# A change to a kernel

A Trainium2 kernel in raw Bass. Each change is traced through the code before it is run; then its result is given, and at the end why.

## The inputs

From the reference program:

~~~python
kernel_name = 'mk_decoder_preln_d1_seqx_r4_f1fa40'
~~~

The reference program's inputs, by name, type and shape:

~~~text
x: float32 [8, 256, 512]
ctx_2048: float32 [8, 256, 512]
mask_Bx1x2048_fk1: float32 [8, 1, 512]
L0_attn_W_qkv: float32 [8192, 512]
L0_attn_W_z: float32 [4096, 512]
L0_attn_W_b: float32 [32, 512]
L0_attn_W_a: float32 [32, 512]
L0_attn_conv_w: float32 [8192, 1, 4]
L0_attn_dt_bias: float32 [32]
L0_attn_A_log: float32 [32]
L0_attn_norm_w: float32 [128]
L0_attn_W_out: float32 [512, 4096]
L0_xattn_Wq: float32 [256, 256]
L0_xattn_bq: float32 [256]
L0_xattn_Wk: float32 [256, 256]
L0_xattn_bk: float32 [256]
L0_xattn_Wv: float32 [256, 256]
L0_xattn_bv: float32 [256]
L0_ffn_W1: float32 [2048, 512]
L0_ffn_W2: float32 [512, 2048]
L0_ffn_W3: float32 [2048, 512]
~~~

## The kernel

This version passes the check below. Parts that the changes do not touch are left out, as marked.

~~~python
from contextlib import ExitStack
import numpy as np
import concourse.bass as bass
from concourse import mybir
F32 = mybir.dt.float32
F32R = mybir.dt.float32r
F16 = mybir.dt.float16
ALU = mybir.AluOpType
ACT = mybir.ActivationFunctionType
AX_X = mybir.AxisListType.X
P = 128
BATCH, SEQ, HID = 8, 256, 512
TILES = BATCH * SEQ // P
TOK = BATCH * SEQ
KT = HID // P
HK, PV, TAPS = 16, 2, 4
NV = HK * PV
CHUNKS = 2 + 2 * PV
WIN = 512
NSEC = TOK // WIN
PIECES = CHUNKS + PV
RING = 2
LEVELS = 7
TRI = SEQ + P
# ... lines 25 to 36 left out
        self.sem, self.n = sem, per_round
    def wait(self, eng, rnd, idx):
        if isinstance(rnd, Section):
            eng.wait_ge(self.sem, rnd.head * (NSEC * self.n) + (rnd.k * self.n + idx + 1))
        else:
            eng.wait_ge(self.sem, rnd * self.n + (idx + 1))
    def wait_before(self, eng, rnd):
        if isinstance(rnd, Section):
            if not rnd.is_first():
                self.wait(eng, rnd + -1, self.n - 1)
        elif not isinstance(rnd, int) or rnd > 0:
            eng.wait_ge(self.sem, rnd * self.n)
class Memory:
    def __init__(self, nc, ctx):
        self.nc, self.ctx = nc, ctx
    def sb(self, name, shape, dt=F32):
        return self.ctx.enter_context(self.nc.sbuf_tensor(name, shape, dt))
    def ps(self, name, shape=(P, 512), dt=F32):
        return self.ctx.enter_context(self.nc.psum_tensor(name, list(shape), dt))
    def sem(self, name):
        return self.nc.alloc_semaphore(name)
    def event(self, name, per_round=1):
        return Event(self.sem(name), per_round)
def layernorm_transposed(nc, tag, x_all, cols, xh, xl, load=None):
    with ExitStack() as ctx:
# ... lines 62 to 67 left out
        bank = [m.ps(f"{tag}bank{i}") for i in range(4)]
        loaded = m.sem(tag + "loaded")
# ... lines 70 to 127 left out
        def _(pe):
            def four(r):
                for u in range(4):
# ... lines 131 to 134 left out
                    for k in range(KT):
                        t = pe.transpose(bank[u][:, k * P:(k + 1) * P], xn[u][:, k * P:(k + 1) * P], cols["ident"])
                    t.then_inc(turned, 1)
# ... lines 138 to 144 stand in the diff
        wh = m.sb("wab_hi", [P, KT, 2 * NV], F32R)
        wl = m.sb("wab_lo", [P, KT, 2 * NV], F32R)
        g = m.sb("gate_raw", [P, TILES, 2 * NV])
        u = m.sb("gate_u", [P, TILES, NV])
        v = m.sb("gate_v", [P, TILES, NV])
        eb = m.sb("gate_eb", [P, TILES, NV])
# ... lines 151 to 165 stand in the diff
            for w in range(NSEC):
# ... lines 167 to 175 left out
            for i in range(TILES):
# ... lines 177 to 182 stand in the diff
            dve.tensor_copy(wh[:, :, :], w[:, :, :]).then_inc(split, 1)
            dve.wait_ge(split, 1)
            dve.tensor_tensor(wl[:, :, :], w[:, :, :], wh[:, :, :].bitcast(F32), ALU.subtract).then_inc(split, 1)
            dve.wait_ge(copied, 2)
            bias = gate_const[:, 0, :].unsqueeze(1).to_broadcast([P, TILES, NV])
            dve.tensor_tensor(u[:, :, :], g[:, :, NV:], bias, ALU.add).then_inc(step, 1)
            dve.wait_ge(step, 1)
# ... lines 190 to 203 left out
        def _(act):
# ... lines 205 to 208 left out
            for j in range(2):
                act.wait_ge(turned, 8 * (j + 1))
                act.activation(g[:, j * 8:(j + 1) * 8, :], bank[j][:, :].rearrange("p (i h) -> p i h", i=8),
                               ACT.Copy).then_inc(copied, 1)
            act.wait_ge(copied, 2)
            act.activation(eb[:, :, :], g[:, :, 0:NV], ACT.Exp, scale=-1.0).then_inc(astep, 1)
            act.activation(ea[:, :], gate_const[:, 1, :], ACT.Exp).then_inc(astep, 1)
            act.wait_ge(step, 3)
# ... lines 217 to 223 stand in the diff
        WC = KT * P
        KEY, QUERY, VALUE, GATE = 0, 1, 2, 2 + PV
# ... lines 226 to 232 left out
        ez = [m.sb(f"exp_z{p}", [P, WIN]) for p in range(PV)]
        sz = [m.sb(f"silu_z{p}", [P, WIN]) for p in range(PV)]
        ksq = m.sb("square", [P, WIN])
        krn = m.sb("rnorm", [P, WIN])
        kn = m.sb("k_normed", [P, WIN])
        v_t = m.sb("v_tok", [P, 2, NM * P])
# ... lines 239 to 247 stand in the diff
        H = W // 2
# ... lines 249 to 251 left out
        u_f = m.sb("u_final", [P, 2, NM * P], F32R)
# ... lines 253 to 261 stand in the diff
        gat = [krn, ksq]
        pj = [m.ps(f"pj{i}") for i in range(2)]
        xp = [m.ps(f"xp{i}") for i in range(2)]
        tp, up = m.ps("tp"), m.ps("up")
        ms = [m.ps(f"ms{i}") for i in range(2)]
        tu_bank = (tp, ms[1])
# ... lines 268 to 276 stand in the diff
            E[name] = m.event("e_" + name, n)
# ... lines 278 to 289 stand in the diff
            b = 1 << lv
            return ap.rearrange("p (n r) -> p n r", r=2 * b)[:, :, odd * b:(odd + 1) * b]
        def half_pair(c, lv):
            b, at = 1 << lv, pair[c]
# ... lines 294 to 318 left out
            pe.matmul(ms[0][:, :], ones, ksq[:, :], start=True, stop=True).then_inc(E["kssp"].sem, 1)
        def pe_kq(pe, t, i):
            if i == 0:
                E["kn"].wait(pe, t, 0)
                E["cv"].wait(pe, t, QUERY * 3 + 2)
            if i == 3:
                E["km"].wait(pe, t, 0)
            bank = (ms[0], ms[1], up, ms[0])[i]
            right, o = (kn, cv[QUERY])[i % 2], (i // 2) * SEQ
            pe.matmul(bank[:, 0:SEQ], kn[:, o:o + P], right[:, o:o + SEQ], start=True, stop=False,
# ... lines 329 to 346 stand in the diff
            E["zc"].wait_before(pe, s)
            for q in range(NM):
                o = (q // PV) * SEQ + c * P
                mm = pe.transpose(pj[c][:, mat(q)], cv[VALUE + q % PV][:, o:o + P], ident)
            mm.then_inc(E["vt"].sem, 1)
# ... lines 352 to 358 stand in the diff
                E["ghi"].wait(pe, s, 1)
                E["glo"].wait(pe, s, 1)
                w_split.wait(pe, hk, 2 * PIECES - 1)
# ... lines 362 to 366 left out
            for p in range(PV):
                for a, b in ((g_hi, wo_hi), (g_hi, wo_lo), (g_lo, wo_hi)):
                    mm = pe.matmul(pj[i % 2][:, :], a[p][:, i * P:(i + 1) * P], b[:, p, :], start=(n == 0),
                                   stop=(n == 3 * PV - 1))
                    n += 1
# ... lines 372 to 379 stand in the diff
                mm = pe.matmul(tu_bank[c][:, mat(q)], u_i[c][:, mat(q)], ident16, start=(q == 0),
                               stop=(q == NM - 1), skip_group_check=True)
            mm.then_inc(E["t0"].sem, 1)
# ... lines 383 to 389 left out
            mm.then_inc(E["xp"].sem, 1)
# ... lines 391 to 405 left out
        def pe_group(pe, bank, left, right, event):
            for q in range(NM):
                mm = pe.matmul(bank[:, mat(q)], left(q), right[:, mat(q)], start=(q == 0), stop=(q == NM - 1),
                               skip_group_check=True)
            mm.then_inc(E[event].sem, 1)
        def pe_section(pe, s, bp, hk, prev, nxt):
            def proj(j, half):
                if j >= GATE:
                    pe_project(pe, s, bp, j, hk, s, half)
                elif nxt:
                    pe_project(pe, s + 1, nxt[1], j, nxt[0], s, half)
# ... lines 417 to 423 left out
            pe_first(pe, s, 1, prev)
# ... lines 425 to 432 stand in the diff
                                                          ("vc", s, 0)) for k in range(2))
# ... lines 434 to 441 left out
            E["uc"].wait(pe, s, 0)
            E["vr"].wait(pe, s, 0)
            pe_group(pe, xp[0], lambda q: u_f[:, 0, mat(q)], v_r, "d0p")
            if nxt:
# ... lines 446 to 477 stand in the diff
                    o = bl * SEQ
                    pe.matmul(xp[p][:, o:o + SEQ], delta[0][:, mat(q)], b_t[:, q, 0:SEQ],
                              start=(bl == 0), stop=False, skip_group_check=True)
# ... lines 481 to 489 stand in the diff
                for half in range(2):
                    pe_project(pe, first, 0, j, 0, None, half)
            pe_norms(pe, first)
# ... lines 493 to 500 stand in the diff
            for i in range(4):
# ... lines 502 to 516 left out
        def act_gate(act, s, p):
            E["pz"].wait(act, s, p)
            E["sz"].wait_before(act, s)
            act.activation(ez[p][:, :], pj[p][:, :], ACT.Exp, scale=-1.0).then_inc(E["ez"].sem, 1)
            E["g2"].wait_before(act, s)
            act.activation(sz[p][:, :], pj[p][:, :], ACT.Copy).then_inc(E["zc"].sem, 1)
        def act_sigmoid(act, s, p):
            E["e1"].wait(act, s, p)
            act.activation(ez[p][:, :], ez[p][:, :], ACT.Ln).then_inc(E["lz"].sem, 1)
            E["lz"].wait(act, s, p)
            act.activation(ez[p][:, :], ez[p][:, :], ACT.Exp, scale=-1.0).then_inc(E["rz"].sem, 1)
# ... lines 528 to 531 left out
            act.activation(ksq[:, :], cv[KEY][:, :], ACT.Square).then_inc(E["ksq"].sem, 1)
        def act_norms(act, t):
            E["kss"].wait(act, t, 0)
            act.activation(krn[:, :], krn[:, :], ACT.Ln, scale=SS_SCALE).then_inc(E["kln"].sem, 1)
            E["kln"].wait(act, t, 0)
            act.activation(krn[:, :], krn[:, :], ACT.Exp, scale=-0.5, bias=cols["half_ln_scale"])\
               .then_inc(E["krn"].sem, 1)
# ... lines 539 to 544 left out
        def act_out_squares(act, s):
            for p in range(PV):
                E["op"].wait(act, s, p)
                act.activation(osq[p][:, :], xp[p][:, :], ACT.Square).then_inc(E["osq"].sem, 1)
        def act_round_gated(act, s, p):
            E["g2"].wait(act, s, p)
            act.activation(g_hi[p][:, :], gat[p][:, :], ACT.Copy).then_inc(E["ghi"].sem, 1)
# ... lines 552 to 560 stand in the diff
            for p in range(PV):
                if prev:
                    act_out_norms(act, s + -1, p)
            for c in range(2):
                E["t0"].wait(act, s, c)
# ... lines 566 to 570 left out
            for lv in range(1, LEVELS):
# ... lines 572 to 578 left out
                        act.activation(u_f[:, c, :], tu_bank[c][:, :], ACT.Copy).then_inc(E["uc"].sem, 1)
# ... lines 580 to 584 left out
                if lv == 4:
                    E["vc"].wait(act, s, 0)
                    act.activation(v_r[:, :], v_t[:, 0, :], ACT.Copy).then_inc(E["vr"].sem, 1)
                if lv == 5 and nxt:
# ... lines 589 to 609 stand in the diff
                act_out_norms(act, s, p)
            for p in range(PV):
                act_round_gated(act, s, p)
        def dve_beta(dve, s, bp, hk):
            E["bt"].wait_before(dve, s)
            dve.tensor_scalar(beta_s[:, :, :], beta[:, 4 * bp:4 * bp + 4, bass.ds(hk * PV, PV)], 1.0, None, ALU.mult)\
               .then_inc(E["beta_s"].sem, 1)
        def dve_conv_weights(dve, t, hk):
            E["cv"].wait_before(dve, t)
# ... lines 619 to 628 stand in the diff
                    E["conv_t"].wait(dve, t, 0)
                    E["cin"].wait(dve, t, j)
                    E["c3"].wait(dve, t, j)
                else:
                    E["cv"].wait(dve, t, j * 3 + 1 - tap)
                out = cv[j][:, :].rearrange("p (b t) -> p b t", b=2)
                dve.scalar_tensor_tensor(out=out, in0=cin[j % 2][:, :, tap:tap + SEQ],
                                         scalar=conv_t[:, j * TAPS + tap:j * TAPS + tap + 1], in1=out,
                                         op0=ALU.mult, op1=ALU.add).then_inc(E["cv"].sem, 1)
                if between and tap:
                    between[2 - tap]()
# ... lines 640 to 675 stand in the diff
                dve.scalar_tensor_tensor(out=by_mat(a_n[:, c, :]), in0=a_t[:, :, sl], scalar=-1.0,
                                         in1=ident.unsqueeze(1).to_broadcast([P, NM, P]), op0=ALU.mult,
                                         op1=ALU.add).then_inc(E["an"].sem, 1)
            for c in range(2):
                E["an"].wait(dve, s, c)
# ... lines 681 to 692 stand in the diff
                dve.scalar_tensor_tensor(out=gat[p][:, :], in0=xp[p][:, :], scalar=cols["norm_w"], in1=gat[p][:, :],
                                         op0=ALU.mult, op1=ALU.mult).then_inc(E["g1"].sem, 1)
            for p in range(PV):
# ... lines 696 to 705 stand in the diff
            dve.tensor_tensor(y_all[:, 4 * bp + i, :], y_all[:, 4 * bp + i, :], pj[i % 2][:, :],
                              ALU.add).then_inc(E["yadd"].sem, 1)
        def dve_rest(dve, s, c):
            E["d0"].wait(dve, s, c)
            if c == 0:
                E["vr"].wait(dve, s, 0)
            dve.tensor_tensor(v_t[:, c, :], v_t[:, c, :], d0[:, :].bitcast(F32), ALU.subtract)\
               .then_inc(E["rd0"].sem, 1)
        def dve_residual(dve, s, c):
            E["rd0"].wait(dve, s, c)
            E["rp"].wait(dve, s, c)
            dve.tensor_tensor(res[:, :], v_t[:, c, :], xp[1][:, :], ALU.subtract).then_inc(E["res"].sem, 1)
        def dve_section(dve, s, bp, hk, prev, nxt):
            t, nhk, nbp = s + 1, (nxt or (0, 0))[0], (nxt or (0, 0))[1]
            dve_beta(dve, s, bp, hk)
            dve_a(dve, s)
            if prev:
# ... lines 723 to 729 stand in the diff
                for c in range(2):
                    E["xp"].wait(dve, s, 2 * (lv - 1) + c)
                    out = x_l[c][lv - 1][:, :].rearrange("p (m n r) -> p m n r", m=NM, r=2 << lv)[:, :, :, 0:1 << lv]
                    of = xp[c][:, 0:H].rearrange("p (m n i) -> p m n i", m=NM, i=1 << lv)
# ... lines 734 to 808 stand in the diff
            def head(hk, first, last):
                for bp in range(NSEC):
                    prev = (hk, bp - 1) if bp else None if first else (hk - 1, NSEC - 1)
                    nxt = (hk, bp + 1) if bp < NSEC - 1 else None if last else (hk + 1, 0)
# ... lines 813 to 815 left out
            with eng.Fori(1, HK - 1) as hk:
# ... lines 817 to 857 stand in the diff
            run(act, act_prologue, act_section, act_epilogue)
# ... lines 859 to 896 left out
def cross_attention(nc, x_all, cols, a):
    with ExitStack() as ctx:
# ... lines 899 to 940 left out
        E = {n: m.event("x_" + n, k) for n, k in dict(
            tn=2, src=32, mb=16, mr4=16, mbq=1, mval=2, mhi=2, mhs=2, mst=2,
            pq=1, pk=1, pv=1, full=2, hi=2, lo=2, vsb=1, vz=2, st0=16 * 10, st1=16 * 10,
            s1=STEPS, rm=STEPS, mt=4, mxh=4, mxl=4, mr0=32, mr1=32, mw=128, sw=64, s2=STEPS, ex=STEPS,
            av=SETS, oc=2, dt=1, rc=1, rt=1, rx=1, mix=3, o=1, x=1).items()}
        loaded, zeroed, ones_in, blank, blank_odd = (m.sem("x_" + n) for n in ("loaded", "zeroed", "ones_in", "blank", "blank_odd"))
# ... lines 947 to 981 left out
            def stack(u, f, e, before):
                if before is not None:
                    E["s2"].wait(sp, before, 16 * e + 15)
                elif u:
                    E["s1"].wait(sp, 0, 16 * e)
                E["sw"].wait(sp, u, 63)
                done = E["st0"] if e == 0 else E["st1"]
                for r in range(4):
                    for side, dst in ((0, qs[f]), (1, ks[f])):
                        part = (r >> 1) if side == 0 else (r & 1)
                        sp.dma_start(dst[r * XD:(r + 1) * XD, e:HH:2, :].bitcast(F32),
                                     parts_d[f, side, part].rearrange("(j e d) t -> e d j t", e=2, d=XD)[e])\
                            .then_inc(done.sem, 16)
# ... lines 995 to 1070 left out
            pe.transpose(turn[0:8, 0:P], mx[g % 2][:, :], cols["ident"]).then_inc(E["mt"].sem, 1)
# ... lines 1072 to 1256 left out
        def dve_masked(dve, u, b, f, i):
            E[("pq", "pk")[i]].wait(dve, u, 0)
            E["lo"].wait_before(dve, u)
            if i == 0:
                E["mbq"].wait(dve, b, 0)
            dve.scalar_tensor_tensor(out=qk_full[i][:, :], in0=pb[:, :], scalar=bqk[:, i, f:f + 1],
                                     in1=(mbq, mbp)[i][:, :], op0=ALU.add, op1=ALU.mult).then_inc(E["full"].sem, 1)
# ... lines 1264 to 1416 left out
        had = m.sb("had", [P, P])
        buf = [m.sb(f"had_buf{i}", [P, FC, HID]) for i in range(2)]
        bank = [m.ps(f"had_bank{i}") for i in range(2)]
        loaded = [m.sem(f"had_loaded{i}") for i in range(4)]
        product, copied, step_v, step_p, hi_done, lo_done = (m.sem("had_" + n) for n in (
            "product", "copied", "step_dve", "step_pool", "hi_done", "lo_done"))
# ... lines 1423 to 1486 left out
        E = {n: m.event("f_" + n, k) for n, k in dict(gp=FG, lp=FG, sg=FG, hid=FG, hhi=FG, hlo=FG, down=FG,
                                                      out=4).items()}
# ... lines 1489 to 1606 left out
def build(nc, a):
    with ExitStack() as ctx:
        m = Memory(nc, ctx)
        y_all = m.sb("x_all", [P, TILES, HID])
        consts = m.sb("consts", [P, P])
        small = m.sb("small", [P, 8])
        ones = m.sb("ones", [P, P])
        cols = dict(ident=consts[:, 0:P], ones=ones[:, :], ln_eps=small[:, 0:1], rms_eps=small[:, 1:2], one=small[:, 2:3],
                    half_ln_scale=small[:, 3:4], norm_w=small[:, 4:5])
        out_v = a["out"].rearrange("b (c p) d -> p (b c) d", p=P)
# ... lines 1617 to 1630 stand in the diff
            with ExitStack() as c0:
                m0 = Memory(nc, c0)
                lmask32 = m0.sb("lmask32", [P, LEVELS, P])
                loaded, made = m0.sem("const_loaded"), m0.sem("const_made")
# ... lines 1635 to 1651 stand in the diff
                    dve.memset(small[:, 1:2], RMS_EPS).then_inc(made, 1)
# ... lines 1653 to 1659 stand in the diff
                        half = lmask32[:, lv, :].rearrange("p (b r) -> p b r", r=2 << lv)[:, :, 0:1 << lv]
                        dve.tensor_copy(half_mask[:, lv - 1, :].rearrange("p (b i) -> p b i", i=1 << lv), half)\
                           .then_inc(made, 1)
# ... lines 1663 to 1671 stand in the diff
            wd_hi = mf.sb("wd_hi", [P, FC, HID], F32R)
            wd_lo = mf.sb("wd_lo", [P, FC, HID], F32R)
            hadamard_weights(nc, a, wd_hi, wd_lo)
            xh = mf.sb("fxh", [P, KT, TOK], F32R)
            xl = mf.sb("fxl", [P, KT, TOK], F32R)
# ... lines 1677 to 1679 left out
        with ExitStack() as c9:
# ... lines 1681 to 1684 left out
            def _(sp):
                for i in range(4):
                    sp.dma_start(out_v[:, 4 * i:4 * i + 4, :], y_all[:, 4 * i:4 * i + 4, :]).then_inc(stored, 16)
                sp.wait_ge(stored, 64)
def host_layout(i):
    f = np.float32
    r = np.arange(P)
# ... lines 1692 to 1699 stand in the diff
    nk = HK * P
# ... lines 1701 to 1704 left out
    w_in = np.ascontiguousarray(w.transpose(0, 1, 4, 3, 2)).reshape(HK, CHUNKS, P, KT * P)
# ... lines 1706 to 1710 left out
    w_in = np.concatenate([w_in, w_out], 1)
# ... lines 1712 to 1718 stand in the diff
        d["x_w" + n] = i["L0_xattn_W" + n].reshape(XS, 2, P).transpose(2, 1, 0)
# ... lines 1720 to 1743 left out
~~~

## The check

Each version is built for the chip and then run in the instruction-level simulator with its race detector on. The run must end, and the outputs must be finite and agree with the reference within bounds. A version can fail by a data race, a semaphore race, a deadlock, NaN or inf, wrong values, a read of memory that it has not written, or a refusal by the build. The simulator fills memory that was never written with NaN and refuses most reads of bytes that still belong to an earlier tile.

## Change 1, to the kernel above

~~~diff
--- before.py
+++ after.py
@@ -138,7 +138,7 @@
             four(0)
             with pe.Fori(1, TILES // 4) as r:
                 four(r)
-def gates(nc, xh, xl, wab_d, gate_const, cols, beta, decay):
+def gates(nc, xh, xl, wab_d, gate_const, cols, beta, decay_rows):
     with ExitStack() as ctx:
         m = Memory(nc, ctx)
         w = m.sb("wab", [P, KT, 2 * NV])
@@ -151,15 +151,21 @@
         sp = m.sb("gate_sp", [P, TILES, NV])
         ea = m.sb("gate_ea", [P, NV])
         gt = m.sb("gate_by_channel", [2 * NV, TOK])
+        decay = m.sb("gate_log_decay", [P, TILES, NV])
         bank = [m.ps(f"gate_bank{i}") for i in range(2)]
         wide = [m.ps(f"gate_wide{i}") for i in range(2)]
         loaded, split, product, taken, turned, copied, step, astep = (m.sem(n) for n in (
             "wab_loaded", "wab_split", "gate_product", "gate_taken", "gate_turned", "gate_copied",
             "gate_dve_step", "gate_act_step"))
+        rows_turned, rows_done, rows_out = (m.sem("gate_" + n) for n in ("rows_turned", "rows_done", "rows_out"))
         block = ctx.enter_context(nc.Block())
         @block.sync
         def _(sync):
             sync.dma_start(w[:, :, :], wab_d).then_inc(loaded, 16)
+            sync.wait_ge(rows_done, NSEC)
+            sync.dma_start(decay_rows.rearrange("w h t -> h w t"), gt[0:NV, :].rearrange("h (w t) -> h w t", w=NSEC))\
+                .then_inc(rows_out, 16)
+            sync.wait_ge(rows_out, 16)
         @block.tensor
         def _(pe):
             pe.wait_ge(split, 2)
@@ -177,6 +183,12 @@
                 pe.wait_ge(taken, i * P // WIN + 1)
                 pe.transpose(bank[i // 8][:, (i % 8) * 2 * NV:(i % 8 + 1) * 2 * NV], gt[:, i * P:(i + 1) * P],
                              cols["ident"][0:2 * NV, 0:2 * NV]).then_inc(turned, 1)
+            pe.wait_ge(step, 7)
+            pe.wait_ge(copied, 2)
+            for i in range(TILES):
+                j = i * P // WIN
+                pe.transpose((wide + bank)[j][0:NV, (i * P) % WIN:(i * P) % WIN + P], decay[:, i, :], cols["ident"])\
+                    .then_inc(rows_turned, 1)
         @block.vector
         def _(dve):
             dve.wait_ge(loaded, 16)
@@ -217,7 +229,10 @@
             act.activation(sp[:, :, :], v[:, :, :], ACT.Exp).then_inc(astep, 1)
             act.wait_ge(astep, 3)
             act.activation(sp[:, :, :], sp[:, :, :], ACT.Ln, bias=cols["one"]).then_inc(astep, 1)
-def delta_net(nc, y_all, xh, xl, w_d, conv_w, cols, kmask, lmask, half_mask, mgt, beta, decay):
+            for w in range(NSEC):
+                act.wait_ge(rows_turned, (w + 1) * WIN // P)
+                act.activation(gt[0:NV, w * WIN:(w + 1) * WIN], (wide + bank)[w][0:NV, :], ACT.Exp).then_inc(rows_done, 1)
+def delta_net(nc, y_all, xh, xl, w_d, conv_w, cols, lmask, half_mask, diag, beta, decay_rows):
     with ExitStack() as ctx:
         m = Memory(nc, ctx)
         NM = 2 * PV
@@ -239,9 +254,9 @@
         v_r = m.sb("rhs_rounded", [P, NM * P], F32R)
         kk = m.sb("kk_masked", [P, 2, TRI])
         qk = m.sb("qk_masked", [P, 2, TRI])
-        dec = m.sb("decays", [P, NM, TRI + 1])
+        dec = m.sb("decays", [P, NM, TRI + 2])
         a_t = m.sb("a_t", [P, NM, TRI])
-        b_t = dec[:, :, 1:]
+        b_t = m.sb("b_t", [P, NM, TRI])
         a_n = m.sb("i_minus_a", [P, 2, NM * P], F16)
         kk16, ez16 = kk[:, :, :].rearrange("p b t -> p (b t)").bitcast(F16), [e[:, :].bitcast(F16) for e in ez]
         W = NM * P
@@ -253,9 +268,7 @@
         d0 = m.sb("delta_first", [P, NM * P], F32R)
         res = m.sb("residual", [P, NM * P], F32R)
         beta_s = m.sb("beta_section", [P, 4, PV])
-        decay_t = m.sb("decay_section", [P, 4, PV])
         conv_t = m.sb("conv_w_section", [P, GATE * TAPS])
-        z_t = [m.sb(f"log_decay{i}", [P, TRI]) for i in range(2)]
         delta = [v_t[:, c, :] for c in range(2)]
         g_hi, g_lo = [u_f[:, p, :] for p in range(PV)], [d0, res]
         osq = [ksq, kn]
@@ -268,9 +281,9 @@
         E = {}
         for name, n in dict(
                 pj=4, cin=4, c3=4, cv=12, pz=2, ez=2, zc=2, e1=2, lz=2, rz=2, sz=2,
-                beta_s=1, decay_t=1, conv_t=1,
-                ksq=1, kssp=1, kss=1, kln=1, krn=1, kn=1, kq=4, km=4, z=8, dp=4, dec=4,
-                vt=2, vc=2, vr=1, at=8, bt=8, an=2, u0=2, t0=2,
+                beta_s=1, conv_t=1,
+                ksq=1, kssp=1, kss=1, kln=1, krn=1, kn=1, kq=4, km=4, dec=4,
+                vt=2, vc=2, vr=1, at=8, bq=8, bt0=4, bt=4, an=2, u0=2, t0=2,
                 xp=2 * LEVELS - 2, xm=2 * LEVELS - 2, tu=2 * LEVELS - 2, tc=2 * LEVELS - 2, uc=2,
                 d0p=2, d0=2, rd0=2, rp=2, res=2, dp2=2, delta=2, cp=1, rhs1=1, rhs1r=1,
                 op=2, osq=2, oss=2, oln=2, ors=2, g1=2, g2=2, ghi=2, glo=2, y=4, yadd=4).items():
@@ -278,12 +291,15 @@
         w_loaded = [m.event(f"w_loaded{i}", 16 * PIECES // RING) for i in range(RING)]
         w_split = m.event("w_split", 2 * PIECES)
         pads, ones_set = m.sem("pads"), m.sem("ones_set")
+        rows_in = m.event("decay_rows_in", 32)
         ident, ident16, ones = cols["ident"], cols["ident16"], cols["ones"]
         block = ctx.enter_context(nc.Block())
         def by_mat(ap):
             return ap.rearrange("p (m t) -> p m t", m=NM)
         def mat(q):
             return slice(q * P, (q + 1) * P)
+        def slot(q):
+            return q % PV * 2 + q // PV
         def half(q):
             return slice(q * (P // 2), (q + 1) * (P // 2))
         def runs(ap, lv, odd=0):
@@ -329,18 +345,6 @@
                       skip_group_check=True)
             pe.matmul(bank[:, SEQ:TRI], kn[:, o + P:o + SEQ], right[:, o + P:o + SEQ], start=False, stop=True,
                       skip_group_check=True).then_inc(E["kq"].sem, 1)
-        dp_bank = (ms[1], ms[0], up, tp)
-        def pe_decay(pe, t, q, s):
-            E["z"].wait(pe, t, 2 * q + 1)
-            if q < 3:
-                E["km"].wait(pe, t, (1, 3, 2)[q])
-            elif s is not None:
-                E["delta"].wait(pe, s, 1)
-            out, z = dp_bank[q], z_t[q % 2]
-            pe.matmul(out[:, 0:SEQ], mgt, z[:, 0:SEQ], start=True, stop=False, skip_group_check=True)
-            pe.matmul(out[:, P:SEQ], ones, z[:, SEQ:TRI], start=False, stop=False, skip_group_check=True)
-            pe.matmul(out[:, SEQ:TRI], mgt, z[:, SEQ:TRI], start=False, stop=True, skip_group_check=True)\
-              .then_inc(E["dp"].sem, 1)
         def pe_values(pe, s, c):
             if c == 0:
                 E["cv"].wait(pe, s, (VALUE + PV - 1) * 3 + 2)
@@ -352,7 +356,7 @@
         def pe_out_norms(pe, s, p, more):
             E["osq"].wait(pe, s, p)
             if more:
-                E["dec"].wait(pe, s + 1, 1)
+                E["km"].wait(pe, s + 1, 3)
             pe.matmul(ms[p][:, :], ones, osq[p][:, :], start=True, stop=True).then_inc(E["oss"].sem, 1)
         def pe_y(pe, s, hk, i, bank_read):
             if i == 0:
@@ -372,8 +376,8 @@
             mm.then_inc(E["y"].sem, 1)
         def pe_first(pe, s, c, after_out):
             E["u0"].wait(pe, s, c)
-            if c == 0:
-                E["dec"].wait(pe, s, 3)
+            if c == 0 and after_out:
+                E["delta"].wait(pe, s + -1, 1)
             elif after_out:
                 E["oln"].wait(pe, s + -1, 1)
             for q in range(NM):
@@ -425,8 +429,7 @@
             proj(KEY, 1)
             gap = {1: (lambda: proj(QUERY, 0), lambda: proj(QUERY, 1)),
                    2: (lambda: proj(VALUE, 0), lambda: proj(VALUE, 1)),
-                   3: (lambda: proj(VALUE + 1, 0), lambda: proj(VALUE + 1, 1)),
-                   6: (lambda: proj(GATE, 0), lambda: proj(GATE, 1))}
+                   3: (lambda: proj(VALUE + 1, 0), lambda: proj(VALUE + 1, 1))}
             if prev:
                 for i in range(2):
                     gap[4 + i] = tuple(lambda k=2 * i + k: pe_y(pe, s + -1, prev[0], k, ("c3", s + 1, VALUE) if nxt else
@@ -446,32 +449,29 @@
                 pe_norms(pe, s + 1)
             E["d0"].wait(pe, s, 0)
             pe_group(pe, xp[1], lambda q: a_t[:, q, 0:P], d0[:, :].bitcast(F32), "rp")
-            proj(GATE + 1, 0)
+            proj(GATE, 0)
             E["res"].wait(pe, s, 0)
             pe_group(pe, tp, lambda q: u_f[:, 0, mat(q)], res, "dp2")
-            proj(GATE + 1, 1)
+            proj(GATE, 1)
             E["delta"].wait(pe, s, 0)
             pe_group(pe, up, lambda q: a_t[:, q, P:SEQ], delta[0], "cp")
-            if nxt:
-                pe_kq(pe, s + 1, 0)
-                E["uc"].wait(pe, s, 1)
-                pe_kq(pe, s + 1, 1)
+            proj(GATE + 1, 0)
             E["rhs1r"].wait(pe, s, 0)
             E["uc"].wait(pe, s, 1)
             pe_group(pe, xp[0], lambda q: u_f[:, 1, mat(q)], v_r, "d0p")
+            proj(GATE + 1, 1)
+            E["d0"].wait(pe, s, 1)
+            pe_group(pe, xp[1], lambda q: a_t[:, q, SEQ:TRI], d0[:, :].bitcast(F32), "rp")
+            if nxt:
+                pe_kq(pe, s + 1, 0)
+                pe_kq(pe, s + 1, 1)
+            E["res"].wait(pe, s, 1)
+            pe_group(pe, tp, lambda q: u_f[:, 1, mat(q)], res, "dp2")
             if nxt:
                 pe_kq(pe, s + 1, 2)
                 pe_kq(pe, s + 1, 3)
-            E["d0"].wait(pe, s, 1)
-            pe_group(pe, xp[1], lambda q: a_t[:, q, SEQ:TRI], d0[:, :].bitcast(F32), "rp")
-            if nxt:
-                pe_decay(pe, s + 1, 0, s)
-            E["res"].wait(pe, s, 1)
-            pe_group(pe, tp, lambda q: u_f[:, 1, mat(q)], res, "dp2")
-            if nxt:
-                pe_decay(pe, s + 1, 1, s)
             E["delta"].wait(pe, s, 1)
-            E["bt"].wait(pe, s, 7)
+            E["bt"].wait(pe, s, 3)
             for p in range(PV):
                 for bl in range(2):
                     q = bl * PV + p
@@ -481,9 +481,6 @@
                     mm = pe.matmul(xp[p][:, o + P:o + SEQ], delta[1][:, mat(q)],
                                    b_t[:, q, SEQ:TRI], start=False, stop=True, skip_group_check=True)
                 mm.then_inc(E["op"].sem, 1)
-            if nxt:
-                pe_decay(pe, s + 1, 2, s)
-                pe_decay(pe, s + 1, 3, s)
         def pe_prologue(pe):
             first = Section(0, 0)
             for j in range(GATE):
@@ -493,8 +490,6 @@
             E["kss"].wait(pe, first, 0)
             for i in range(4):
                 pe_kq(pe, first, i)
-            for q in range(NM):
-                pe_decay(pe, first, q, None)
         def pe_epilogue(pe, s, hk):
             for p in range(PV):
                 pe_out_norms(pe, s, p, False)
@@ -552,9 +547,6 @@
         def act_section(act, s, bp, hk, prev, nxt):
             if prev:
                 act_out_squares(act, s + -1)
-            for q in range(NM):
-                E["dp"].wait(act, s, q)
-                act.activation(dec[:, q, 1:], dp_bank[q][:, 0:TRI], ACT.Exp).then_inc(E["dec"].sem, 1)
             for c in range(2):
                 E["vt"].wait(act, s, c)
                 act.activation(v_t[:, c, :], pj[c][:, :], ACT.Copy).then_inc(E["vc"].sem, 1)
@@ -589,21 +581,32 @@
                     act_square(act, s + 1, s)
             E["d0p"].wait(act, s, 0)
             act.activation(d0[:, :], xp[0][:, :], ACT.Copy).then_inc(E["d0"].sem, 1)
-            act_gate(act, s, 0)
             if nxt:
                 act_norms(act, s + 1)
-            act_gate(act, s, 1)
-            act_sigmoid(act, s, 0)
+            act_gate(act, s, 0)
             E["d0p"].wait(act, s, 1)
             E["delta"].wait(act, s, 0)
             act.activation(d0[:, :], xp[0][:, :], ACT.Copy).then_inc(E["d0"].sem, 1)
+            act_gate(act, s, 1)
+            act_sigmoid(act, s, 0)
+            if nxt:
+                act_kq(act, s + 1, 0)
+                act_kq(act, s + 1, 1)
+                act_kq(act, s + 1, 2)
+                act_kq(act, s + 1, 3)
             act_sigmoid(act, s, 1)
+        def act_kq(act, t, i):
+            E["kq"].wait(act, t, i)
+            act.activation((kk, qk)[i % 2][:, i // 2, :], (ms[0], ms[1], up, ms[0])[i][:, 0:TRI], ACT.Copy)\
+                .then_inc(E["km"].sem, 1)
         def act_prologue(act):
             first = Section(0, 0)
             for j in range(GATE):
                 act_conv(act, first, j)
             act_square(act, first, None)
             act_norms(act, first)
+            for i in range(4):
+                act_kq(act, first, i)
         def act_epilogue(act, s, hk):
             act_out_squares(act, s)
             for p in range(PV):
@@ -619,10 +622,6 @@
             E["c3"].wait_before(dve, t)
             dve.tensor_scalar(conv_t[:, :], conv_w[:, bass.ds(hk * (GATE * TAPS), GATE * TAPS)], 1.0, None, ALU.mult)\
                .then_inc(E["conv_t"].sem, 1)
-        def dve_decay_columns(dve, t, bp, hk):
-            E["z"].wait_before(dve, t)
-            dve.tensor_scalar(decay_t[:, :, :], decay[:, 4 * bp:4 * bp + 4, bass.ds(hk * PV, PV)], 1.0, None, ALU.mult)\
-               .then_inc(E["decay_t"].sem, 1)
         def dve_conv(dve, t, j, between=()):
             for tap in (2, 1, 0):
                 if tap == 2:
@@ -640,36 +639,26 @@
         def dve_gate(dve, s, p):
             E["ez"].wait(dve, s, p)
             dve.tensor_scalar(ez[p][:, :], ez[p][:, :], 2.0 ** 63, 1.0, ALU.min, ALU.add).then_inc(E["e1"].sem, 1)
-        def dve_silu(dve, s, p):
-            E["rz"].wait(dve, s, p)
-            dve.tensor_tensor(sz[p][:, :], sz[p][:, :], ez[p][:, :], ALU.mult).then_inc(E["sz"].sem, 1)
         def dve_norm_guard(dve, t):
             E["kssp"].wait(dve, t, 0)
             dve.tensor_scalar(krn[:, :], ms[0][:, :], 1e-24, None, ALU.max).then_inc(E["kss"].sem, 1)
         def dve_normed(dve, t):
             E["krn"].wait(dve, t, 0)
             dve.tensor_tensor(kn[:, :], cv[KEY][:, :], krn[:, :], ALU.mult).then_inc(E["kn"].sem, 1)
-        def dve_masked(dve, t, i):
-            E["kq"].wait(dve, t, i)
-            dve.tensor_tensor((kk, qk)[i % 2][:, i // 2, :], (ms[0], ms[1], up, ms[0])[i][:, 0:TRI],
-                              kmask[:, i % 2, :], ALU.mult).then_inc(E["km"].sem, 1)
         def dve_decays(dve, t, q):
-            if q >= 2:
-                E["dp"].wait(dve, t, q - 2)
-            else:
-                E["dp"].wait_before(dve, t)
-                E["decay_t"].wait(dve, t, 0)
-            for c, sl in enumerate((slice(0, SEQ), slice(SEQ, TRI))):
-                dve.tensor_scalar(z_t[q % 2][:, sl], kmask[:, 1, sl], decay_t[:, 2 * (q // PV) + c, q % PV:q % PV + 1], None,
-                                  ALU.mult).then_inc(E["z"].sem, 1)
+            if q == 0:
+                rows_in.wait(dve, t, 31)
+            i = slot(q)
+            dve.tensor_tensor_scan(dec[:, i, :], dec[:, i, :], diag, 0.0, ALU.mult, ALU.add).then_inc(E["dec"].sem, 1)
         def dve_a(dve, s):
             E["km"].wait(dve, s, 3)
             E["beta_s"].wait(dve, s, 0)
             for q in range(NM):
                 E["dec"].wait(dve, s, q)
                 for c, sl in enumerate((slice(0, SEQ), slice(SEQ, TRI))):
+                    before = dec[:, slot(q), sl.start + c:sl.stop + c]
                     dve.scalar_tensor_tensor(out=a_t[:, q, sl], in0=kk[:, q // PV, sl],
-                                             scalar=beta_s[:, 2 * (q // PV) + c, q % PV:q % PV + 1], in1=dec[:, q, sl],
+                                             scalar=beta_s[:, 2 * (q // PV) + c, q % PV:q % PV + 1], in1=before,
                                              op0=ALU.mult, op1=ALU.mult).then_inc(E["at"].sem, 1)
             E["at"].wait(dve, s, 7)
             for c, sl in enumerate((slice(0, P), slice(SEQ, TRI))):
@@ -681,12 +670,6 @@
                 dve.tensor_tensor(by_mat(u_i[c]), by_mat(a_n[:, c, :]),
                                   lmask[:, :].unsqueeze(1).to_broadcast([P, NM, P]), ALU.mult)\
                    .then_inc(E["u0"].sem, 1)
-        def dve_b(dve, q, c):
-            sl = (slice(0, SEQ), slice(SEQ, TRI))[c]
-            dve.scalar_tensor_tensor(out=b_t[:, q, sl], in0=qk[:, q // PV, sl],
-                                     scalar=beta_s[:, 2 * (q // PV) + c, q % PV:q % PV + 1],
-                                     in1=dec[:, q, sl.start + 1:sl.stop + 1],
-                                     op0=ALU.mult, op1=ALU.mult).then_inc(E["bt"].sem, 1)
         def dve_gated(dve, s):
             for p in range(PV):
                 E["ors"].wait(dve, s, p)
@@ -696,10 +679,6 @@
                 E["g1"].wait(dve, s, p)
                 E["sz"].wait(dve, s, p)
                 dve.tensor_tensor(gat[p][:, :], gat[p][:, :], sz[p][:, :], ALU.mult).then_inc(E["g2"].sem, 1)
-        def dve_gated_rest(dve, s, p):
-            E["ghi"].wait(dve, s, p)
-            dve.tensor_tensor(g_lo[p][:, :], gat[p][:, :], g_hi[p][:, :].bitcast(F32), ALU.subtract)\
-               .then_inc(E["glo"].sem, 1)
         def dve_y(dve, s, bp, i):
             E["y"].wait(dve, s, i)
             E["yadd"].wait_before(dve, s)
@@ -723,7 +702,6 @@
                 dve_gated(dve, s + -1)
             if nxt:
                 dve_conv_weights(dve, t, nhk)
-                dve_decay_columns(dve, t, nbp, nhk)
             for lv in range(1, LEVELS):
                 if lv in (5, 6) and prev:
                     dve_y(dve, s + -1, prev[1], 2 * lv - 9)
@@ -734,75 +712,51 @@
                     keep = half_mask[:, lv - 1, :].rearrange("p (n i) -> p n i", i=1 << lv).unsqueeze(1)
                     dve.tensor_tensor(out, of, keep.to_broadcast([P, NM, P >> (lv + 1), 1 << lv]), ALU.mult)\
                        .then_inc(E["xm"].sem, 1)
-                fill = None
-                if lv == 2 and prev:
-                    fill = [lambda p=p: dve_gated_rest(dve, s + -1, p) for p in range(PV)]
-                elif lv in (1, 3, 5):
-                    fill = [lambda i=i: dve_b(dve, (lv - 1) // 2, i) for i in range(2)]
                 if lv == 4 and prev:
                     dve_y(dve, s + -1, prev[1], 0)
                 if lv < 5 and nxt:
-                    dve_conv(dve, t, lv - 1, fill or ())
-                elif fill:
-                    for f in fill:
-                        f()
+                    dve_conv(dve, t, lv - 1)
                 if lv == 5 and prev:
                     dve_y(dve, s + -1, prev[1], 2)
-                if lv in (5, 6) and nxt:
-                    dve_decays(dve, t, lv - 5)
-                if lv == 6:
-                    for i in range(2):
-                        dve_b(dve, 3, i)
             dve_rest(dve, s, 0)
             if nxt:
                 dve_norm_guard(dve, t)
             dve_residual(dve, s, 0)
-            dve_gate(dve, s, 0)
             if nxt:
                 dve_normed(dve, t)
             E["dp2"].wait(dve, s, 0)
             dve.tensor_tensor(delta[0], tp[:, :], d0[:, :].bitcast(F32), ALU.add).then_inc(E["delta"].sem, 1)
+            if nxt:
+                dve_decays(dve, t, 0)
             E["cp"].wait(dve, s, 0)
             dve.tensor_tensor(v_t[:, 1, :], v_t[:, 1, :], up[:, :], ALU.subtract).then_inc(E["rhs1"].sem, 1)
             E["rhs1"].wait(dve, s, 0)
             dve.tensor_copy(v_r[:, :], v_t[:, 1, :]).then_inc(E["rhs1r"].sem, 1)
+            dve_gate(dve, s, 0)
+            if nxt:
+                dve_decays(dve, t, 1)
+            dve_rest(dve, s, 1)
+            if nxt:
+                dve_decays(dve, t, 2)
+            dve_residual(dve, s, 1)
             dve_gate(dve, s, 1)
             if nxt:
-                dve_masked(dve, t, 0)
-                dve_masked(dve, t, 1)
-            dve_rest(dve, s, 1)
-            if nxt:
-                dve_masked(dve, t, 2)
-                dve_masked(dve, t, 3)
-            dve_residual(dve, s, 1)
-            if nxt:
-                dve_decays(dve, t, 2)
+                dve_decays(dve, t, 3)
             E["dp2"].wait(dve, s, 1)
             dve.tensor_tensor(delta[1], tp[:, :], d0[:, :].bitcast(F32), ALU.add).then_inc(E["delta"].sem, 1)
-            if nxt:
-                dve_decays(dve, t, 3)
-            dve_silu(dve, s, 0)
-            dve_silu(dve, s, 1)
         def dve_prologue(dve):
             first = Section(0, 0)
-            dve.wait_ge(pads, 3)
+            dve.wait_ge(pads, 4)
             dve.wait_ge(ones_set, 2 * (LEVELS - 1))
             dve_conv_weights(dve, first, 0)
-            dve_decay_columns(dve, first, 0, 0)
             for j in range(GATE):
                 dve_conv(dve, first, j)
-            dve_decays(dve, first, 0)
-            dve_decays(dve, first, 1)
             dve_norm_guard(dve, first)
             dve_normed(dve, first)
-            for i in range(4):
-                dve_masked(dve, first, i)
-            dve_decays(dve, first, 2)
-            dve_decays(dve, first, 3)
+            for q in range(NM):
+                dve_decays(dve, first, q)
         def dve_epilogue(dve, s, hk):
             dve_gated(dve, s)
-            for p in range(PV):
-                dve_gated_rest(dve, s, p)
             for i in range(4):
                 dve_y(dve, s, NSEC - 1, i)
         def run(eng, prologue, section, epilogue):
@@ -817,41 +771,94 @@
                 head(hk, False, False)
             head(HK - 1, False, True)
             epilogue(eng, Section(HK - 1, NSEC - 1), HK - 1)
-        def load_weights(sp, hk, first):
-            for j in range(PIECES):
+        def load_weights(sp, hk, pieces):
+            for j in pieces:
                 if j >= RING:
                     w_split.wait(sp, hk, 2 * (j - RING) + 1)
-                elif not first:
+                elif hk:
                     w_split.wait(sp, hk - 1, 2 * (j + PIECES - RING) + 1)
                 sp.dma_start(w_raw[:, j % RING, :], w_d[hk, j]).then_inc(w_loaded[j % RING].sem, 16)
+        def load_decays(sp, hk, bp):
+            if hk or bp:
+                E["at"].wait(sp, hk * NSEC + bp - 1, 7)
+                E["bt"].wait(sp, hk * NSEC + bp - 1, 3)
+            else:
+                sp.wait_ge(pads, 4)
+            rows = decay_rows[bp, hk * PV:(hk + 1) * PV, :].rearrange("p (b t) -> (p b) t", b=2).unsqueeze(0)
+            sp.dma_start(dec[:, :, 1:SEQ + 1], rows.to_broadcast([P, NM, SEQ])).then_inc(rows_in.sem, 16)
+            sp.dma_start(dec[:, :, SEQ + 2:], rows[:, :, P:].to_broadcast([P, NM, P])).then_inc(rows_in.sem, 16)
         @block.sync
         def _(sp):
-            load_weights(sp, 0, True)
-            with sp.Fori(1, HK) as hk:
-                load_weights(sp, hk, False)
-        def split_weights(pool, hk, first):
-            for j in range(PIECES):
+            load_weights(sp, 0, range(4))
+            load_decays(sp, 0, 0)
+            load_weights(sp, 0, range(4, PIECES))
+            for hk in range(HK):
+                for bp in range(1, NSEC):
+                    load_decays(sp, hk, bp)
+                if hk < HK - 1:
+                    load_weights(sp, hk + 1, range(4))
+                    load_decays(sp, hk + 1, 0)
+                    load_weights(sp, hk + 1, range(4, PIECES))
+        def split_weights(pool, hk, pieces):
+            for j in pieces:
                 hi, lo = (w_hi[:, j, :], w_lo[:, j, :]) if j < CHUNKS else (wo_hi[:, j - CHUNKS, :],
                                                                             wo_lo[:, j - CHUNKS, :])
                 w_loaded[j % RING].wait(pool, hk, 16 * (j // RING) + 15)
-                if not first and j < CHUNKS:
+                if hk and j < CHUNKS:
                     E["pj" if j < GATE else "pz"].wait(pool, hk * NSEC - 1, j % 4)
-                elif not first:
+                elif hk:
                     E["y"].wait_before(pool, hk * NSEC)
                 raw = w_raw[:, j % RING, :]
                 pool.tensor_copy(hi, raw).then_inc(w_split.sem, 1)
                 w_split.wait(pool, hk, 2 * j)
                 pool.tensor_tensor(lo, raw, hi.bitcast(F32), ALU.subtract).then_inc(w_split.sem, 1)
+        def pool_b(pool, s, q):
+            E["km"].wait(pool, s, q // PV * 2 + 1)
+            E["beta_s"].wait(pool, s, 0)
+            if s:
+                E["op"].wait(pool, s - 1, PV - 1)
+            for c, sl in enumerate((slice(0, SEQ), slice(SEQ, TRI))):
+                pool.tensor_scalar(b_t[:, q, sl], qk[:, q // PV, sl], beta_s[:, 2 * (q // PV) + c, q % PV:q % PV + 1],
+                                   None, ALU.mult).then_inc(E["bq"].sem, 1)
+            E["dec"].wait(pool, s, q)
+            E["bq"].wait(pool, s, 2 * q + 1)
+            pool.tensor_tensor(b_t[:, q, 0:SEQ], b_t[:, q, 0:SEQ], dec[:, slot(q), 1:SEQ + 1], ALU.mult)\
+                .then_inc(E["bt0"].sem, 1)
+            pool.tensor_tensor(b_t[:, q, SEQ:], b_t[:, q, SEQ:], dec[:, slot(q), SEQ + 2:], ALU.mult).then_inc(E["bt"].sem, 1)
+        def pool_gated_rest(pool, s, p):
+            E["ghi"].wait(pool, s, p)
+            pool.tensor_tensor(g_lo[p][:, :], gat[p][:, :], g_hi[p][:, :].bitcast(F32), ALU.subtract)\
+                .then_inc(E["glo"].sem, 1)
+        def pool_silu(pool, s, p):
+            E["rz"].wait(pool, s, p)
+            pool.tensor_tensor(sz[p][:, :], sz[p][:, :], ez[p][:, :], ALU.mult).then_inc(E["sz"].sem, 1)
         @block.gpsimd
         def _(pool):
             for i in range(2):
                 pool.memset(cin[i][:, :, 0:TAPS - 1], 0.0).then_inc(pads, 1)
-            pool.memset(dec[:, :, 0:1], 1.0).then_inc(pads, 1)
-            split_weights(pool, 0, True)
+            pool.memset(dec[:, :, 0:1], 0.0).then_inc(pads, 1)
+            pool.memset(dec[:, :, SEQ + 1:SEQ + 2], 0.0).then_inc(pads, 1)
+            split_weights(pool, 0, range(PIECES))
             for x in x_l[0] + x_l[1]:
                 pool.tensor_copy(by_mat(x[:, :]), ident16.unsqueeze(1).to_broadcast([P, NM, P])).then_inc(ones_set, 1)
-            for hk in range(1, HK):
-                split_weights(pool, hk, False)
+            for hk in range(HK):
+                for bp in range(NSEC):
+                    s = hk * NSEC + bp
+                    for q in range(NM):
+                        pool_b(pool, s, q)
+                    if s:
+                        for p in range(PV):
+                            pool_gated_rest(pool, s - 1, p)
+                    if hk and bp == 0:
+                        split_weights(pool, hk, (GATE, GATE + 1))
+                    if hk and bp == 0:
+                        split_weights(pool, hk, (CHUNKS, CHUNKS + 1))
+                    if hk < HK - 1 and bp == 2:
+                        split_weights(pool, hk + 1, range(GATE))
+                    for p in range(PV):
+                        pool_silu(pool, s, p)
+            for p in range(PV):
+                pool_gated_rest(pool, HK * NSEC - 1, p)
         @block.scalar
         def _(act):
             act.preload_act_table_set(LOG_EXP)
@@ -1617,14 +1624,13 @@
         with ExitStack() as attn:
             ma = Memory(nc, attn)
             ident16 = ma.sb("ident16", [P, P], F16)
-            mgt = ma.sb("mgt", [P, P])
+            diag = ma.sb("scan_diag", [P, TRI + 2])
             cols.update(ident16=ident16[:, :])
             xh = ma.sb("xh", [P, KT, TOK], F32R)
             xl = ma.sb("xl", [P, KT, TOK], F32R)
             beta = ma.sb("beta", [P, TILES, NV])
-            decay = ma.sb("decay", [P, TILES, NV])
             conv_w = ma.sb("conv_w", [P, HK * 4 * TAPS])
-            kmask = ma.sb("kmask", [P, 2, TRI])
+            decay_rows = nc.dram_tensor("decay_by_head", [NSEC, NV, WIN], F32).ap()
             lmask = ma.sb("lmask", [P, P], F16)
             half_mask = ma.sb("half_mask", [P, LEVELS - 1, P // 2], F16)
             gate_const = ma.sb("gate_const", [P, 2, NV])
@@ -1635,17 +1641,16 @@
                 block = c0.enter_context(nc.Block())
                 @block.sync
                 def _(sp):
-                    sp.dma_start(mgt[:, :], a["consts"][:, P:2 * P]).then_inc(loaded, 16)
+                    sp.dma_start(diag[:, :], a["scan_diag"]).then_inc(loaded, 16)
                     sp.dma_start(consts[:, :], a["consts"][:, 0:P]).then_inc(loaded, 16)
                     sp.dma_start(lmask32[:, :, :], a["lmask"]).then_inc(loaded, 16)
-                    sp.dma_start(kmask[:, :, :], a["kmask"]).then_inc(loaded, 16)
                     sp.dma_start(conv_w[:, :], a["conv_w"]).then_inc(loaded, 16)
                     sp.dma_start(gate_const[:, :, :], a["gate_const"]).then_inc(loaded, 16)
                     sp.dma_start(small[:, 4:5], a["norm_w"]).then_inc(loaded, 16)
                     xv = a["x"].rearrange("b (c p) d -> p (b c) d", p=P)
                     for i in range(4):
                         sp.dma_start(y_all[:, 4 * i:4 * i + 4, :], xv[:, 4 * i:4 * i + 4, :]).then_inc(loaded, 16)
-                    sp.wait_ge(loaded, 176)
+                    sp.wait_ge(loaded, 160)
                 @block.vector
                 def _(dve):
                     dve.memset(small[:, 0:1], LN_EPS).then_inc(made, 1)
@@ -1653,7 +1658,7 @@
                     dve.memset(small[:, 2:3], 1.0).then_inc(made, 1)
                     dve.memset(small[:, 3:4], 0.5 * float(np.log(SS_SCALE))).then_inc(made, 1)
                     dve.memset(ones[:, :], 1.0).then_inc(made, 1)
-                    dve.wait_ge(loaded, 176)
+                    dve.wait_ge(loaded, 160)
                     dve.tensor_copy(ident16[:, :], consts[:, 0:P]).then_inc(made, 1)
                     dve.tensor_copy(lmask[:, :], lmask32[:, 0, :]).then_inc(made, 1)
                     for lv in range(1, LEVELS):
@@ -1663,9 +1668,9 @@
                     dve.wait_ge(made, 6 + LEVELS)
             with nc.cleanup_on_exit():
                 layernorm_transposed(nc, "ln1_", y_all, cols, xh, xl)
-            gates(nc, xh, xl, a["w_ab"], gate_const, cols, beta, decay)
-            delta_net(nc, y_all, xh, xl, a["w_in"], conv_w, cols, kmask, lmask, half_mask, mgt[:, :],
-                      beta, decay)
+            gates(nc, xh, xl, a["w_ab"], gate_const, cols, beta, decay_rows)
+            delta_net(nc, y_all, xh, xl, a["w_in"], conv_w, cols, lmask, half_mask, diag[:, :],
+                      beta, decay_rows)
         cross_attention(nc, y_all, cols, a)
         with ExitStack() as ffn:
             mf = Memory(nc, ffn)
@@ -1692,8 +1697,9 @@
     ident = (r[:, None] == r[None, :]).astype(f)
     mgt = (r[:, None] > r[None, :]).astype(f)
     had = np.array([[(-1.0) ** bin(x & y).count("1") for y in range(P)] for x in range(P)], f)
-    strict, upper, full = (r[:, None] < r[None, :]), (r[:, None] <= r[None, :]), np.ones((P, P), bool)
-    kmask = np.stack([np.concatenate([strict, full, strict], 1), np.concatenate([upper, full, upper], 1)], 1)
+    full = np.ones((P, P), bool)
+    none = np.zeros((P, 1), f)
+    scan_diag = np.concatenate([none, ident, np.zeros((P, P), f), none, ident], 1)
     lmask = [((r[:, None] >> l) % 2 == 1) & ((r[None, :] >> l) == (r[:, None] >> l) - 1) | (ident > 0)
              for l in range(LEVELS)]
     lmask = np.stack([lmask[0].T] + lmask[1:], 1)
@@ -1712,7 +1718,7 @@
     w_ab = np.concatenate([i["L0_attn_W_b"], i["L0_attn_W_a"]], 0).reshape(2 * NV, KT, P).transpose(2, 1, 0)
     gc = np.stack([i["L0_attn_dt_bias"], i["L0_attn_A_log"]])
     gate_const = np.broadcast_to(gc[None], (P, 2, NV))
-    d = dict(x=i["x"], consts=np.concatenate([ident, mgt, had, full.astype(f)], 1), kmask=kmask.astype(f),
+    d = dict(x=i["x"], consts=np.concatenate([ident, mgt, had, full.astype(f)], 1), scan_diag=scan_diag,
              lmask=lmask.astype(f), w_in=w_in, conv_w=conv, w_ab=w_ab, gate_const=gate_const,
              norm_w=i["L0_attn_norm_w"].reshape(P, 1))
     for n in "qkv":
~~~

### Trace

**Step 1. Hunks in order.**
- `gates`: `decay` becomes local; new semaphores `rows_turned`, `rows_done`, `rows_out`; PE transposes `decay` into `(wide + bank)[j]`; ACT exponentiates into `gt[0:NV]`; SP stores to DRAM `decay_rows`.
- `delta_net` buffers: `dec` grows to `TRI + 2`; `b_t` becomes its own tensor; `decay_t` and `z_t` go.
- Events: `z`, `dp`, `decay_t` go; `bq=8`, `bt0=4`, `bt=4`, `rows_in` (32 per round) arrive; `slot(q)` is added.
- PE: `pe_decay` goes; `pe_out_norms` waits on `km`; `pe_first` waits on `delta`; gate projections and `pe_kq` move later.
- ACT: the Exp into `dec` goes; `act_kq` copies `ms[0]`, `ms[1]`, `up` into `kk`/`qk`.
- DVE: `dve_decays` becomes an in-place scan with `diag`; `dve_b`, silu and gated-rest move to Pool.
- SP and Pool: unrolled loops, `load_decays`, `pool_b`, new order of `split_weights`.
- `build` and host: `diag` replaces `mgt` and `kmask`; `loaded` goes from 176 to 160.

**Step 2. Counts.** The `loaded` semaphore has six DMAs plus four loads of x: 10 × 16 = 160, which agrees. `pads` is 2 + 2 = 4. Per section `bq` is 4 × 2 = 8, `bt0` and `bt` are 4, `dec` is 4, `km` is 4, and `rows_in` is 2 × 16 = 32. `rows_in.wait(dve, t, 31)` needs 32(t+1). Round t+1's DMAs wait on `at(t, 7)`, which follows that wait, so two rounds are never in flight together.

**Step 3. `gates` additions.** Tile i goes to bank j = i // 4 at columns (i % 4)·128. ACT reads bank w after `rows_turned ≥ 4(w+1)`, while PE writes a different bank. Are the banks free? `bank` was read by the copies, closed by `pe.wait_ge(copied, 2)`. `wide` was closed earlier by the `taken` waits. PE's old reads of `gt` finish before `turned`, then `copied`, then the new transposes, so ACT's overwrite of `gt` is ordered. The lines that write `decay` and raise `step` to 7 are left out. SP waits on `rows_out` before the block ends.

**Step 4. Layout and scan.** `(p b) t` gives row p·2 + b. With q = b·PV + p, `slot(q) = (q % 2)·2 + q // 2` equals p·2 + b. Column 0 and column 257 are memset to 0, columns 1..256 hold tokens 0..255, and columns 258..385 hold tokens 128..255, so all 386 columns are written. The scan is state = dec·state + diag. At row r the state is 0 up to column r, 1 at column r+1, then a running product. The zero at column 257 resets the state for the second chunk. `before` for c = 0 is columns 0:256 and for c = 1 is 257:385, zero for token j ≤ r, which is the old strict mask. `pool_b` reads 1:257 and 258:386, the inclusive mask. After the scan, columns 0 and 257 hold 0·state + 0, so the pads stay zero for later sections. The values match the old exp-of-sum form. Whether the builder accepts `out` equal to the first input of the scan, the Trainium skill does not say.

**Step 5. Reload of `dec`.** The question is whether the DMA for section s overtakes a reader from s−1. DVE's readers close with `E["at"].wait(sp, ..., 7)`. Pool's readers close with `E["bt"].wait(sp, ..., 3)`. The `bt0` instruction of q = 3 is never waited on directly. It precedes the `bt` instruction on the same partitions, and the Trainium skill, "GPSIMD Engine Reference", states that each core finishes its share of one instruction before starting the next. PE's read of `b_t[:, 3, 0:SEQ]` rests on the same order.

**Step 6. Who read `qk` before, and what held the next write.** Before the change, `dve_b(s)` read `qk` and `dve_masked(t)` wrote it later on DVE. Now Pool reads it in `pool.tensor_scalar(b_t[:, q, sl], qk[:, q // PV, sl], ...)`, and ACT writes it in `act_kq(act, s + 1, 1)` and `(…, 3)`. The only wait in `act_kq` is `E["kq"].wait(act, t, i)`. Is `pool_b(s)` ordered before `act_kq(s+1)` by some chain?

- PE: `pe_kq` waits on `kn`, `cv` and `km`. `E["bt"].wait(pe, s, 3)` comes after all four `pe_kq(s+1)`.
- DVE: the printed waits on Pool events are `sz(s−1)` in `dve_gated` and `E["bt"].wait_before(dve, s)`. Both Pool instructions come before `pool_b(s)` in Pool's order.
- A chain through SP exists: `bt(s, 3)` → `load_decays(s+1)` → `rows_in` → `dve_decays(dve, t, 0)`. On DVE that scan precedes `rhs1r(s)`. PE waits `E["rhs1r"].wait(pe, s, 0)` before `pe_kq(s+1, 0)`. ACT then waits on `kq`.

The chain orders the accesses, and the same chain covers `kk` through `at(s, 7)`.

**Step 7. Deadlock in that chain.** SP's order is `load_decays(hk, 1..3)`, then weights 0..3 of hk+1. Slot 0 waits on `w_split(hk−…)` for piece 6 of head hk, split at bp = 0. Pieces 0..3 of hk+1 are split at s = 4hk+2, after `pool_b(s)`. They wait on `pj((hk+1)·4 − 1, j)`, which section s projects. `load_decays(hk, 3)` needs `bt(4hk+2)`, already given. `pool_silu(s)` follows the splits and waits on ACT, which needs nothing later from Pool. Pieces 4 and 5 load after `load_decays(hk+1, 0)` and are split in section 4(hk+1) after `pool_b`. `proj(GATE)` comes late in that section. Pieces 6 and 7 are split after `pool_gated_rest(s−1)` and wait on `E["y"].wait_before(pool, hk * NSEC)`, meaning all `y` of section 4hk−1. `pe_y` of that section waits on `w_split(prev hk, 15)` and `glo`, both already given. No cycle appears.

**Step 8. PSUM banks after the moves.**
- `ms[1]` is also `tu_bank[1]`; `pe_kq(s+1, 1)` now follows `E["uc"].wait(pe, s, 1)`.
- `up` was read by DVE for `rhs1`; PE's `rhs1r` wait precedes `pe_kq(…, 2)`.
- `ms[0]` was read by `dve_norm_guard`; `kn` follows `kss` through `krn`.
- `pe_out_norms` writes `ms[p]` after `km(s+1, 3)`; ACT's queue is FIFO, so copy 1 came before copy 3.
- - `up` is rewritten by the `cp` group after `pe_first`, whose `u0(s)` follows `km(s, 3)` in `dve_a`.
- `tp` is closed by `delta(s−1, 1)`.
- `pj[0]` at `proj(GATE, 0)` depends on waits inside `pe_project`, which are left out.

**Step 9. Aliases moved to Pool.** `osq = [ksq, kn]`: `act_out_squares(s)` writes `kn` after `op(s)`, which PE issues after `pe_kq`. `g_lo = [d0, res]` is written after `ghi(s−1)`, downstream of `op(s−1)` and `delta`. `gat` (`krn`, `ksq`) is read by `pool_gated_rest(s−1)` and rewritten by `act_square(s+1)` at lv 5, whose waits are left out. `dve_norm_guard` follows `kssp`, after `pe_y` waited on `glo`. `ez16` and `kk16` feed `x_l` or `u_i` through lines left out. `ez` is read by `pool_silu(s−1)`, ahead of DVE's `sz` wait in `dve_gated`. All Pool operands are in SBUF.

**Step 10. `beta_s` and `b_t`.** `dve_beta(s)` waits for `bt` to reach 4s, which follows Pool's `bq` reads of `beta_s`. Pool's overwrite of `b_t` waits on `op(s−1, 1)`.

**Step 11. Space.** Added per partition: `b_t` 6144 B, `dec` 16 B, and `diag` 1544 B. Removed: `z_t` 3072 B, `decay_t` 32 B, `mgt` 512 B, `kmask` 3072 B, and `decay` 2048 B. The net in `delta_net` is −1032 B.

**Step 12. Forecast.** No printed line leaves a certain fault. The riskiest new access is ACT's overwrite of `qk` against Pool's reads, closed by the chain that ends at `E["rhs1r"].wait(pe, s, 0)`. Next is the unwaited `bt0`, which rests on Pool's per-core order; a race report there is the likeliest failure. The version is expected to pass.

Verdict before the run: it passes the check (chance of passing: 60 in 100).

### Result

The version failed with a data race.

~~~text
RaceCondition: Single-core race (core 0)
WRITE(exp_z1) without proper synchronization with prior op READ(exp_z1) which is Pool instruction #55, but this WRITE is only synchronized with Pool instructions through #53.
Prior Instruction I-1198 :  PL TensorTensor wait:S[e_rz]>=2 out=[dt.float32@silu_z1_set:[[512, 128], [1, 512]]] in=[dt.float32@silu_z1_set:[[512, 128], [1, 512]], dt.float32@exp_z1_set:[[512, 128], [1, 512]]] op=AluOpType.mult  update:S[e_sz]++1
Current Instruction I-10811 : DVE TensorTensor wait:S[e_an]>=4 out=[dt.float16@exp_z1_set+512:[[1024, 128], [1, 512]]] in=[dt.float16@i_minus_a_set+512:[[1024, 128], [1, 512]], dt.float16@lmask_set:[[128, 128], [0, 4], [1, 128]]] op=AluOpType.mult  update:S[e_u0]++1
~~~

## Trying a fix

The prior access is Pool's `pool_silu(pool, 0, 1)`: it waits `e_rz` ≥ 2, reads `exp_z1` and raises `e_sz`. The current one is DVE's c = 1 write of `u_i[c]` in `dve_a`, for section 1, into float16 elements 512 to 1023 of the same buffer. Change 1 moved silu from DVE to Pool, so that DVE's own waits on `at` and `an` no longer cover its read. `dve_section` calls `dve_a(s)` before `dve_gated(s-1)`, which holds the first `sz` wait, so step 9's ordering does not protect this write. Pool #55 is the read; the coverage through #53 likely ends at `bt(0, 3)`, reached through `rows_in`. A repair must make DVE wait for both silu reads of s-1 before either `u_i` write. Placed before the `an` loop, one wait covers both without delaying `a_t` or `a_n`; ACT's next `ez` writes already wait for `sz`.

~~~diff
--- before.py
+++ after.py
@@ -666,4 +666,5 @@
                                          in1=ident.unsqueeze(1).to_broadcast([P, NM, P]), op0=ALU.mult,
                                          op1=ALU.add).then_inc(E["an"].sem, 1)
+            E["sz"].wait_before(dve, s)
             for c in range(2):
                 E["an"].wait(dve, s, c)
~~~

The new wait needs `sz` of s-1 complete, and PE and ACT reach the aliased buffers only through `u0`. No cycle appears: silu of s-1 needs `rz(s-1)`, whose DVE inputs precede `dve_a(s)`, and `dve_gated` already demands the same count soon after. No count or space changes. Left-out waits around `act_square`, `pe_project` and the `kk16` aliases could still hide a second race, which is the main risk. Chance of passing: 77 in 100.

The patched version passed the check.

The run confirms that the `sz` wait closes the pair; the patched version was not run on a chip. It cures the fault. It orders the c = 0 write too, which the message does not name, so "before either `u_i` write" asks for more than the run shows to be needed. "only through `u0`" guessed at left-out lines; `act_gate` also writes `ez`, behind `sz`.

## Why change 1 failed

The rule is in the Trainium skill, "Trainium Architecture — The Big Picture": engines run independently, and only semaphores order them. Before the change, `dve_silu` ran on DVE at the end of the previous section, ahead of the next `dve_a` in one queue, and the waits in `dve_a` on DVE's own `at` and `an` counts covered its read before the `u_i` write. On a chip a late Pool would multiply `sz[1]` by fp16 matrix bits (not run).

The trace in hindsight. Step 9 went wrong: "`ez` is read by `pool_silu(s−1)`, ahead of DVE's `sz` wait in `dve_gated`." It assumed that DVE writes nothing into `ez` before that wait. The sentence before had noted that `ez16` feeds `x_l` or `u_i`, without following the `u_i` case. The exact mapping is left out, but `ez16` is printed as an fp16 view of `ez`, and the order of `dve_a` and `dve_gated` is printed too.

Step 11 holds: 7704 B added and 8736 B removed give −1032 B per partition while `delta_net` runs, counting `diag`, `mgt`, `kmask` and `decay` of the enclosing scope. Step 12 took over the error of step 9: its forecast of a pass was false, and neither access that it ranked as riskiest is the pair in the message. Its worry, the unwaited `bt0`, stands unchanged in the patched version, which passed the check; that settles nothing about the chip.

To carry over. When a read moves to another engine, find the next write to the same bytes under every bitcast or alias name, and check that a wait which covers the moved read, directly or through a chain of other engines, comes before that write in the writer's program order, not merely somewhere in the same section.
